# A change to a kernel

A Trainium2 kernel in raw Bass. Each change is traced through the code before it is run; then its result is given, and at the end why.

## The inputs

From the reference program:

~~~python
kernel_name = 'mk_decoder_postln_d1_seqx_r4_4fc5f6'
~~~

The reference program's inputs, by name, type and shape:

~~~text
x: float32 [2, 512, 1024]
ctx_4096: float32 [2, 1024, 1024]
L0_attn_wq: float32 [4096, 1024]
L0_attn_wk: float32 [1024, 1024]
L0_attn_wv: float32 [1024, 1024]
L0_attn_wo: float32 [1024, 4096]
L0_xattn_x1_scale: float32 [1]
L0_xattn_x1_zp: float32 [1]
L0_xattn_x2_scale: float32 [1]
L0_xattn_x2_zp: float32 [1]
L0_ffn_w_gate: float32 [2752, 1024]
L0_ffn_w_up: float32 [2752, 1024]
L0_ffn_w_down: float32 [1024, 2752]
~~~

## The kernel

This version passes the check below. Parts that the changes do not touch are left out, as marked.

~~~python
from contextlib import ExitStack
import concourse.bass as bass
from concourse import mybir
F32 = mybir.dt.float32
F32R = mybir.dt.float32r
BF16 = mybir.dt.bfloat16
U32 = mybir.dt.uint32
U8 = mybir.dt.uint8
I32 = mybir.dt.int32
ALU = mybir.AluOpType
ACT = mybir.ActivationFunctionType
AX_X = mybir.AxisListType.X
P = 128
BATCH, SEQ, DM = 2, 512, 1024
TOK = BATCH * SEQ
TILES = TOK // P
TPB = SEQ // P
DC = DM // P
HQ, HKV, HD = 32, 8, 128
GROUP = HQ // HKV
UNITS = GROUP * BATCH
# ... lines 22 to 41 left out
QUADS = (HQ + 2 * HKV) // 2
KH = DC // 2
# ... lines 44 to 52 left out
FIRST_SLOT = 5
G1, G2, G3, G4, G5, G6, G7 = range(7)
G_FIRST, G_LAST = 2, FC - 2
def wait(engine, semaphore, count):
    if not isinstance(count, int) or count > 0:
        engine.wait_ge(semaphore, count)
def build(nc, x_rows, x_cols, w_att, ctx_rows, x1_scale, x1_zp, x2_scale, x2_zp, w_gu, w_down, out):
    with ExitStack() as stack:
        def sem(name):
            return stack.enter_context(nc.semaphore(name))
# ... lines 63 to 73 left out
        ident_bf = place("ident_bf", [P, P], BF16)
# ... lines 75 to 150 left out
        x_q = place("x_q", [P, 2, DM], BF16, at_t + 8192)
        x2_whole = place("x2_whole", [P, DC, P], F32, at_t + 20480)
        ctx_sum = place("ctx_sum", [P, BATCH, DM], F32, at_r4 + 32768)
        x_qt = place("x_qt", [P, 2, DC, P], BF16, at_r4 + 40960)
        at_x = xo_at[PA11]
        xt_h = place("xt_h", [P, DC, TOK], F32R, at_x)
        xt_l = place("xt_l", [P, DC, TOK], F32R, at_x + 32768)
# ... lines 158 to 168 left out
        xb_h = place("xb_h", [P, DC, SEQ], F32R, fast(48))
        xb_l = place("xb_l", [P, DC, SEQ], F32R, fast(64))
# ... lines 171 to 175 left out
        xb_raw = place("xb_raw", [P, DC, SEQ], F32, fast(144 - 8))
# ... lines 177 to 205 left out
        def bank(i):
            return ps[:, i, :]
# ... lines 208 to 255 left out
        exp_done = sem("exp_done")
        inverted = sem("inverted")
        p_normed = sem("p_normed")
        pt_done = sem("pt_done")
        p_high = sem("p_high")
        p_low = sem("p_low")
        p_masked = sem("p_masked")
        pv_done = sem("pv_done")
        o_high = sem("o_high")
        o_low = sem("o_low")
        wo_done = sem("wo_done")
        y_added = sem("y_added")
        ctx_loaded = [sem("ctx_loaded0"), sem("ctx_loaded1")]
        ctx_scaled = sem("ctx_scaled")
        ctx_rounded = sem("ctx_rounded")
        ctx_quant = sem("ctx_quant")
        sum_done = sem("sum_done")
        sum_ready = sem("sum_ready")
        ln_step = [sem(f"ln_step{k}") for k in range(3)]
        ln_var = [sem(f"ln_var{k}") for k in range(3)]
        ln_root = [sem(f"ln_root{k}") for k in range(3)]
        ln_scale = [sem(f"ln_scale{k}") for k in range(3)]
        ln_done = [sem(f"ln_done{k}") for k in range(3)]
        x_scaled_done = sem("x_scaled_done")
# ... lines 280 to 286 stand in the diff
        x1_moved = sem("x1_moved")
        cross_done = sem("cross_done")
        cross_added = sem("cross_added")
        x2_turned = sem("x2_turned")
        x2_copied = sem("x2_copied")
        x2_low = sem("x2_low")
        sizes_ready = sem("sizes_ready")
        sample_loaded = sem("sample_loaded")
        size_step = sem("size_step")
        fr_loaded = [sem("fr_loaded0"), sem("fr_loaded1")]
        fu_made = sem("fu_made")
        fu_checked = sem("fu_checked")
        fu_added = sem("fu_added")
        fu_kept = [sem("fu_kept0"), sem("fu_kept1")]
        misfit_found = sem("misfit_found")
        misfit_row = sem("misfit_row")
        misfit_sum = sem("misfit_sum")
        path_chosen = sem("path_chosen")
        stored = sem("stored")
        one_path = [sem(f"one_path{k}") for k in range(38)]
        of_fast = iter(one_path)
        x2_kept = next(of_fast)
        x2_back = [next(of_fast), next(of_fast)]
# ... lines 310 to 363 left out
        k_rows = nc.dram_tensor("k_rows", (HKV, BATCH, P, SEQ), F32).ap()
        v_rows = nc.dram_tensor("v_rows", (HKV, BATCH, P, SEQ), F32).ap()
        q_rows = nc.dram_tensor("q_rows", (HKV, GROUP, BATCH, P, SEQ), F32).ap()
        wo_high = nc.dram_tensor("wo_high", (HKV + 1, GROUP, P, DM), F32).ap()
        wo_low = nc.dram_tensor("wo_low", (HKV + 1, GROUP, P, DM), F32).ap()
# ... lines 369 to 372 left out
        def contexts(g, j, first, last):
            if not first and not last and j in (1, 3):
                return [(g * 2 + (j // 2 - 2), j // 2, g)]
            if last and 1 <= j <= 4:
                k = 2 * (HKV - 2) + j - 1
# ... lines 378 to 449 left out
        OUT_BLOCKS = HKV * 2 * TILES
        TILE_ADDED = [OUT_BLOCKS - 13, OUT_BLOCKS - 12] + [OUT_BLOCKS - 14 + 2 * t for t in range(2, TILES)]
        S1, Z1, S2, Z2, R1, R2, S12, NZ2S, NZ1S, KNZ2, SIZE_G, SIZE_U, SIZE_D, INV_G, INV_U, INV_D, SIZE_G128, SIZE_D128, TOP, TOP128, UNROUND, RAISE, FULL = range(23)
        u_gu = nc.dram_tensor("u_gu", (FC + 10, 2, P, DM), F32).ap()
        u_dn = nc.dram_tensor("u_dn", (FC + 3, P, DM), BF16).ap()
        x2_rows = nc.dram_tensor("x2_rows", (TILES, P, DM), F32).ap()
        def is_down(s):
            return s >= EARLY_GU if s < EARLY else (s - EARLY) % UNITS >= 6
        def size_of(s):
            return 2 if is_down(s) else s % 2
        def tile_of(g, s, gu, dn, gu_lead=0, lead=0):
            if s < EARLY:
                return dn[FC - EARLY_D + s - EARLY_GU + lead] if is_down(s) else gu[FC - 1 + gu_lead, s]
            j = s - EARLY
            if is_down(s):
                return dn[g * 2 + (j - 8 + lead)]
            return gu[g * 3 + (j // 2 - 3 + gu_lead), j % 2]
        def place_of(s):
            return s % 2 + (2 if s >= EARLY else 0)
        def unit_at(s):
            return f_down[place_of(s)] if is_down(s) else f_unit[place_of(s)]
        def early_tile(n, k):
            if n < UNITS_FROM or n >= UNITS_FROM + len(EARLY_STEPS) or k not in EARLY_STEPS[n - UNITS_FROM]:
                return None
            before = EARLY_STEPS[:n - UNITS_FROM]
            return sum(len(steps) for steps in before) + EARLY_STEPS[n - UNITS_FROM].index(k)
# ... lines 476 to 481 stand in the diff
        U_STEPS = 2
        def g_count(n):
            return n - (G_FIRST - 1)
        def g_at(n, k):
            if isinstance(n, int) and n == G_LAST:
                return n * 7 - 15 + (G1, G6, G2, G7, G4, G5, None, G3).index(k) + 1
            if isinstance(n, int) and n == G_LAST - 1 and k == G3:
                return g_at(G_LAST, G5) + 1
            if isinstance(n, int) and n == G_FIRST and k != G3:
                return (G1, G6, G2, G7, G5, G4).index(k) + 1
            return n * 7 + ((G1, G6, None, G2, G7, G5, G4).index(k) - 14 if k != G3 else -5)
        def s_count(n, k):
            return n * 4 + (k + 1 - 4 * G_FIRST)
        S3_SLOT, S2_SLOT, S1_SLOT, S4_SLOT = range(4)
        def sum_place(parity, k):
            return {S3_SLOT: parity, S2_SLOT: 2, S1_SLOT: 3, S4_SLOT: 4 + parity}[k]
        def g_bank(n, k):
            first = 4 if n % 2 == 0 else 0
            return bank(first + {G1: 0, G2: 0, G6: 1, G7: 1, G5: 2, G3: 2, G4: 3}[k])
        def g_weight(parity, k):
            if k in (G1, G2, G4):
                half = 0 if k == G1 else 1
# ... lines 504 to 536 left out
        def _(sp):
            def quad_source(n, row):
                if n < HKV:
                    return w_att[2 * n % HKV + row, n // (HKV // 2)]
                head = 2 * (n - HKV) + row
                return w_att[head // GROUP, 2 + head % GROUP]
            def quad_rows(n, row, b):
                if n < HKV:
                    return (k_rows, v_rows)[n // (HKV // 2)][2 * n % HKV + row, b]
                head = 2 * (n - HKV) + row
# ... lines 547 to 624 left out
            def slot(g, j, first, last):
# ... lines 626 to 645 left out
                if not first and j in (0, 2):
                    if last:
                        for odd in range(2):
                            load_context(2 * (HKV - 2) + j + odd, odd)
# ... lines 650 to 701 left out
                        keep_head(head // GROUP, head % GROUP + e, e, head + e + 1)
                        if head + 2 < HQ:
                            load_head((head + 2) // GROUP, (head + 2) % GROUP + e, e, None)
            keep_tile(None, EARLY - 1)
            for j in range(UNITS):
                slot(0, j, True, False)
            wait_kept(QUADS)
            for j in range(UNITS):
                slot(1, j, False, False)
            with sp.Fori(2, HKV - 1) as g:
                for j in range(UNITS):
                    slot(g, j, False, False)
            for j in range(UNITS):
                slot(HKV - 1, j, False, True)
            def load_chunk(n, e):
                for i in range(2):
                    sp.dma_start(plain(gq[e][:, i, :]), u_gu[n + 10, i]).then_inc(gq_loaded[e], 16)
            def load_next(n, e):
                sp.wait_ge(g_done, g_at(n - 2, G4))
                sp.wait_ge(ws_made, s_count(n, S4_SLOT) - 8)
                load_chunk(n, e)
            def keep_x2(t):
                sp.wait_ge(ln_done[1], t + 1)
# ... lines 725 to 731 stand in the diff
            path = choose(sp)
# ... lines 733 to 738 stand in the diff
                        sp.wait_ge(x2_turned, t)
                        sp.wait_ge(x2_kept, 16 * (t + 1))
                        load_chunk(e, e)
                sp.wait_ge(x2_kept, 16 * TILES)
                sp.wait_ge(whole_done, 7)
                load_chunk(2, 0)
                sp.wait_ge(whole_done, 9)
                load_chunk(3, 1)
                sp.wait_ge(early_added, 4)
                sp.wait_ge(u_product, EARLY_UNITS)
                with sp.Fori(2, D_NEAR + 2) as r:
                    for odd in range(2):
                        load_next(r * 2 + odd, odd)
                    load_down(r - 2)
                with sp.Fori(D_NEAR + 2, G_LAST // 2) as r:
                    for odd in range(2):
                        load_next(r * 2 + odd, odd)
                load_next(G_LAST, 0)
                sp.wait_ge(g_done, g_at(G_LAST, G2))
                for c in range(D_NEAR, FC - 1):
                    sp.dma_start(d_far[:, c - D_NEAR, :], u_dn[c + 3]).then_inc(ud_late[(c - D_NEAR) // 8], 16)
                sp.dma_start(d_far[P - REST:P, FC - 1 - D_NEAR, :], u_dn[FC - 1 + 3][0:REST, :]).then_inc(ud_late[1], 16)
                sp.dma_start(d_far[0:P - REST, FC - 1 - D_NEAR, :], u_dn[FC - 1 + 3][REST:P, :]).then_inc(ud_late[1], 16)
                sp.wait_ge(g_done, g_at(G_LAST, G4))
                for t in range(TILES):
                    sp.dma_start(rows2[:, t, :], x2_rows[t]).then_inc(x2_back[t // TPB], 16)
                for t in range(TILES):
                    sp.wait_ge(ln_done[2], t + 1)
# ... lines 767 to 772 stand in the diff
                    for i in range(2):
                        sp.wait_ge(f_low, c * 2 + (i - 1))
                        sp.dma_start(w_raw[:, i, :], w_gu[c, i]).then_inc(f_loaded[i], 16)
                for part in range(2):
                    for i in range(2):
                        if part == 0:
                            sp.wait_ge(f_low, 2 * FC - 1 + i)
                        else:
                            sp.wait_ge(d_low, FC - 1 + i)
                        sp.dma_start(w_raw[:, i, :], w_down[i]).then_inc(d_loaded[i], 16)
                    with sp.Fori(1, FC // 2) as c:
                        for i in range(2):
                            sp.wait_ge(d_low, c * 2 + (part * FC + i - 1))
                            sp.dma_start(w_raw[:, i, :], w_down[c * 2 + i]).then_inc(d_loaded[i], 16)
                for t in range(TILES):
                    sp.wait_ge(rows_done, t + 1)
                    sp.dma_start(out[t], resid[:, t, :]).then_inc(stored, 16)
                sp.wait_ge(stored, 16 * TILES)
        @block.tensor
        def _(pe):
            def plain_product(k, x_block, into, w, start, stop):
                xh, xl = x_operand(x_block)
                pe.wait_ge(w_low, block_count(0, w))
# ... lines 796 to 854 left out
            def turn_probs(g, j):
# ... lines 856 to 860 left out
                wait(pe, p_low, n)
# ... lines 862 to 864 left out
            def values(g, j):
# ... lines 866 to 879 left out
                last.then_inc(pv_done, 1)
            def turn_values(g, b):
                pe.wait_ge(v_loaded, g * BATCH * 16 + (b * 16 + 16))
                wait(pe, p_low, g * UNITS + b * GROUP)
# ... lines 884 to 910 left out
            def out_tile(t):
                if t == TPB:
                    pe.wait_ge(o_low, HKV * UNITS)
# ... lines 914 to 917 left out
            def slot_of(g, j, first, last):
                early = first and j < 6
                scores(g, j)
                if early:
                    for event in SLOT_PRODUCTS[j]:
                        product(*late_product(event))
                else:
                    out_slot(g, j, 0, last)
                if not first or j >= 2:
                    values(g, j - 2)
                if not first or j >= 1:
                    turn_probs(g, j - 1)
                if not early:
                    out_slot(g, j, 1, last)
                if j % GROUP == 0:
                    turn_values(g, j // GROUP)
            def sum_context(b, half):
                pe.wait_ge(ctx_quant, (b + 1) * KC)
                pe.wait_ge(cur_copied, HKV * UNITS)
                pe.wait_ge(merged, HKV * UNITS)
                wait(pe, sum_ready, b)
                for c in range(KC):
                    last = pe.matmul(bank(2 + half), ones_bf[:, :],
# ... lines 941 to 957 stand in the diff
                    pe.wait_ge(sum_ready, 1)
                    pe.wait_ge(path_chosen, 1)
                wait(pe, shift_ready, t)
                for c in range(KC):
                    last = pe.matmul(bank(5)[:, 0:1], x_qt[:, t % 2, c, :], ones_bf[:, 0:1],
                                     start=(c == 0), stop=(c == KC - 1))
                last.then_inc(rows_summed, 1)
                wait(pe, cross_added, t)
                for half in range(NH):
                    for c in range(KC):
                        last = pe.matmul(bank(half), x_qt[:, t % 2, c, :],
                                         ctx_quantised((t // TPB) * KC + c)[:, half * HALF:(half + 1) * HALF],
                                         start=(c == 0), stop=(c == KC - 1))
                last.then_inc(cross_done, 1)
            def turn_x2(t, general):
                pe.wait_ge(ln_done[1], t + 1)
                wait(pe, x2_copied, t if general else min(t, TPB))
                if not general:
                    wait(pe, x2_taken, t - TPB)
                if t == 0:
                    pe.wait_ge(sum_ready, BATCH)
                for c in range(DC):
                    last = pe.transpose(bank(2 + c // 4)[:, (c % 4) * P:(c % 4 + 1) * P],
                                        resid[:, t, c * P:(c + 1) * P], ident[:, :])
                last.then_inc(x2_turned, 1)
            def slot(i, general=False):
                if i + 2 < TILES:
# ... lines 985 to 992 stand in the diff
            plain_product(1, X11, 7, PS1, True, False)
            plain_product(2, X12, 1, PA11, True, False)
            plain_product(3, X12, 6, PS1, True, False)
            plain_product(4, X21, 0, PA12, False, True)
            plain_product(5, X21, 7, PA22, False, True)
            plain_product(6, X22, 1, PA12, False, True)
            plain_product(7, X22, 6, PA22, False, True)
            for i in FIRST_ORDER:
                product(1, i, True)
            with pe.Fori(1, HQ // 4 + 1) as r:
                for odd in range(2):
                    for i in PRODUCTS:
                        product(r * 2 + odd, i)
            for n in range(HQ // 2 + HEADS_FROM, QUADS - 2):
                for i in PRODUCTS:
                    product(n, i)
            pe.wait_ge(consts, CONSTS)
            for j in range(UNITS):
                slot_of(0, j, True, False)
            with pe.Fori(1, HKV - 1) as g:
                for j in range(UNITS):
                    slot_of(g, j, False, False)
            g = HKV - 1
# ... lines 1016 to 1029 left out
            for i in range(2, FIRST_SLOT):
# ... lines 1031 to 1093 left out
            def gate_up(pair, m):
# ... lines 1095 to 1099 left out
                for k in range(2):
                    w = 2 * i + k
                    for c in range(DC):
# ... lines 1103 to 1107 left out
                        last = pe.matmul(dst, wl, xt_h[:, c, rows], start=False, stop=(c == DC - 1))
# ... lines 1109 to 1114 left out
                    for half in range(NH):
                        if start:
                            if part == 0 and t == 0 and half == 0:
                                pe.wait_ge(v_done, 2 * FC)
                            if part == 1:
                                pe.wait_ge(dn_left if half == 0 else dn_right, t + 1)
                        cols = slice(half * HALF, (half + 1) * HALF)
                        pe.matmul(bank(t * NH + half), rows, w_h[:, slot, cols], start=start, stop=False)
                        last = pe.matmul(bank(t * NH + half), rows, w_l[:, slot, cols], start=False, stop=stop)
                    if stop:
                        last.then_inc(down_done, 1)
                if not stop:
                    last.then_inc(d_used, 1)
            path = choose(pe)
            with pe.If(path == 0):
                for i in range(FIRST_SLOT, TILES + 2):
                    slot(i)
                pe.wait_ge(y_added, OUT_BLOCKS)
                pe.wait_ge(x2_low, TPB)
                pe.wait_ge(gq_loaded[0], 32)
                first_half(6, gq[0][:, 0, :])
                first_half(7, gq[0][:, 1, :])
                slot(TILES + 2)
# ... lines 1138 to 1144 stand in the diff
                first_half(5, gq[1][:, 1, :])
                slot(TILES + 4)
                pe.wait_ge(cross_added, TILES)
                pe.wait_ge(jw_loaded, 16)
                first_half(0, jw)
                left_rest(4, gq[1][:, 0, :], 3)
                left_rest(5, gq[1][:, 1, :], 4)
                left_rest(0, jw, 5)
                pe.wait_ge(x2_taken, TPB)
                pe.wait_ge(t_low, 10)
                pe.wait_ge(u_silu, C0_LEFT + 1)
                right_product(6, gq[0][:, 0, :])
                pe.wait_ge(u_product, C0_LEFT + 1)
                right_product(7, gq[0][:, 1, :])
                right_product(2, gq[1][:, 0, :])
                right_product(3, gq[1][:, 1, :])
                pe.wait_ge(t_low, 11)
                pe.wait_ge(x2_taken, TPB + 1)
                chunk_of(2, 0, 64)
                chunk_of(3, 1, 64)
                with pe.Fori(2, G_LAST // 2 - 1) as r:
                    for odd in range(2):
                        chunk_of(r * 2 + odd, odd, r * 32 + 32)
                for n in (G_LAST - 2, G_LAST - 1):
                    chunk_of(n, n % 2, n // 2 * 32 + 32)
                n = G_LAST
                chunk_products(n, 0, n // 2 * 32 + 32, [(k, n, 0) for k in (G1, G6, G2, G7, G4, G5)] + [(G3, n - 1, 1)])
                pe.wait_ge(u_silu, left(n - 1) + 1)
                right_product(0, jw)
                chunk_products(n, 0, 0, [(G3, n, 0)])
                for t in range(2):
                    down_tile(t, t, True)
                with pe.Fori(1, TILES // 2) as r:
                    for k in range(2):
                        down_tile(r * 2 + k, k, False)
            with pe.Else():
# ... lines 1181 to 1187 stand in the diff
                for m in range(4):
                    gate_up(0, m)
                with pe.Fori(1, PAIRS) as pair:
                    for m in range(4):
                        gate_up(pair, m)
                for part in range(2):
                    off = part * (FC % 4)
                    for c in range(2):
                        down(part, c, (c + off) % 4, c == 0, False)
                    with pe.Fori(0, DN_TURNS) as r:
                        for k in range(4):
                            down(part, r * 4 + (2 + k), (2 + k + off) % 4, False, False)
                    for c in range(FC - 4, FC):
                        down(part, c, (c + off) % 4, False, c == FC - 1)
        @block.scalar
        def _(act):
            def x_split(block, c):
                x_arrived(act, block, c)
                act.activation(chunk(x_operand(block)[0], c), x_raw(block, c), ACT.Copy).then_inc(x_high, 1)
            def x_sum_split(i, c):
                act.wait_ge(x_sum, c + 1 if i == PS1 else KH + 3 * c + 1 + (PS3, PS2, PA22).index(i))
                act.activation(chunk(xo_h[i], c), chunk(xf_l[i], c), ACT.Copy).then_inc(x_high, 1)
            def plain_block(i, row, half, part):
                act.wait_ge(first_raw[part], 16)
                act.activation(wb_h[i][:, :], a_block(0, row, half), ACT.Copy).then_inc(w_high, 1)
            def plain_copy(k, into, dst):
                act.wait_ge(prod_done, 5 + k)
                act.activation(dst[:, :], bank(into), ACT.Copy).then_inc(c1_done, 1)
            def block_high(n, r, odd, i):
# ... lines 1217 to 1221 left out
                act.activation(wb_h[i][:, :], weight_source(odd, i), ACT.Copy).then_inc(w_high, 1)
            def first_sum(n):
                act.wait_ge(prod_done, product_count(n, PA11))
                act.wait_ge(c11_kept, n * 16)
                act.activation(c_1[:, :], prod_ps[PA11], ACT.Copy).then_inc(c1_done, 1)
            def first_corner(n):
                act.wait_ge(prod_done, product_count(n, PA12))
                act.wait_ge(sums_done, corner_count(n, S_3))
                act.activation(c_1[:, :], prod_ps[PA12], ACT.Copy).then_inc(c1_done, 1)
# ... lines 1231 to 1239 left out
            def query_high(g, j):
# ... lines 1241 to 1243 left out
                act.activation(q_h[:, j % 2, :], q_raw[:, :], ACT.Copy).then_inc(q_high, 1)
            def key_high(g, b):
                act.wait_ge(k_loaded, g * BATCH * 16 + (b * 16 + 16))
                wait(act, scores_done, g * UNITS + (b - 1) * GROUP)
                act.activation(k_h[b % BATCH][:, :], k_raw[:, :], ACT.Copy).then_inc(k_high, 1)
            def value_high(g, b):
                act.wait_ge(vt_done, g * BATCH + (b + 1))
                wait(act, pv_done, g * UNITS + (b - 1) * GROUP)
                act.activation(v_h[b][:, :, :], qt(turn_ps), ACT.Copy).then_inc(v_high, 1)
            def copy_current(g, j):
# ... lines 1254 to 1256 left out
                act.activation(prob[:, j % 2, 1:TPB, :], score_ps[:, 1:TPB, P:2 * P], ACT.Copy).then_inc(cur_copied, 1)
# ... lines 1258 to 1265 left out
            def probs_high(g, j):
# ... lines 1267 to 1269 left out
                act.activation(pt_h[:, :, :], qt(turn_ps), ACT.Copy).then_inc(p_high, 1)
            def sums_high(g, j):
                n = g * UNITS + j
                par, b, h = unit(j)
                act.wait_ge(pv_done, n + 1)
# ... lines 1275 to 1279 left out
                act.activation(o_h[b][:, h, :], o_ps, ACT.Copy).then_inc(o_high, 1)
            def head_high(n, e):
# ... lines 1282 to 1289 left out
                act.activation(wp_h[e][:, :], wp_raw[e][:, :], ACT.Copy).then_inc(wp_high, 1)
            def make_tile(g, s):
# ... lines 1292 to 1298 left out
                act.activation(unit_at(s)[:, :], f_raw[place_of(s)][:, :], ACT.Copy, scale=param(INV_G + size_of(s))).then_inc(fu_made, 1)
# ... lines 1300 to 1397 left out
                    query_high(0, 0)
            act.wait_ge(fu_kept[0], 16 * EARLY // 2)
            for j in range(UNITS):
                slot_of(0, j, True, False)
            with act.Fori(1, HKV - 1) as g:
                for j in range(UNITS):
                    slot_of(g, j, False, False)
            for j in range(UNITS):
                slot_of(HKV - 1, j, False, True)
            def root(k, t):
                act.wait_ge(ln_var[k], t + 1)
                act.activation(ln_of(k, t)[:, 15:16], ln_of(k, t)[:, 14:15], ACT.Sqrt).then_inc(ln_root[k], 1)
            def normed(k, t):
                act.wait_ge(ln_scale[k], t + 1)
                x = rows2 if k == 2 else resid
                act.activation(x[:, t, :], x[:, t, :], ACT.Identity, bias=ln_of(k, t)[:, 20:21],
                               scale=ln_of(k, t)[:, 19:20]).then_inc(ln_done[k], 1)
            def scale_rows(t):
                act.wait_ge(ln_done[0], t + 1)
                if t == 0:
                    act.wait_ge(misfit_row, 1)
                    for e in range(2):
                        act.wait_ge(fu_kept[e], 16 * U_TILES // 2)
# ... lines 1421 to 1431 stand in the diff
                act.activation(shift[:, t % 2, :], bank(5)[:, 0:1], ACT.Copy, scale=param(NZ2S)).then_inc(shift_ready, 1)
            def columns_high(t):
                act.wait_ge(x2_turned, t + 1)
                if t == 0:
                    act.wait_ge(ctx_quant, BATCH * KC)
                act.activation(xt_h[:, :, t * P:(t + 1) * P], ps[:, 2:4, :].rearrange("p a (c q) -> p (a c) q", q=P),
                               ACT.Copy)
            def columns_whole(t):
                wait(act, x2_low, t)
                act.activation(x2_whole[:, :, :], ps[:, 2:4, :].rearrange("p a (c q) -> p (a c) q", q=P),
                               ACT.Copy).then_inc(x2_copied, 1)
            def left_high(t):
                act.wait_ge(x2_turned, t + 1)
                if t == 0:
                    act.wait_ge(ctx_quant, BATCH * KC)
                act.activation(xb_h[:, :, t * P:(t + 1) * P], ps[:, 2:4, :].rearrange("p a (c q) -> p (a c) q", q=P),
                               ACT.Copy)
            def left_whole(t):
                act.activation(xb_raw[:, :, t * P:(t + 1) * P], ps[:, 2:4, :].rearrange("p a (c q) -> p (a c) q", q=P),
                               ACT.Copy).then_inc(x2_copied, 1)
            def right_high(t):
                act.wait_ge(x2_turned, t + 1)
                cols = slice((t - TPB) * P, (t - TPB + 1) * P)
                act.activation(x22_h[:, :, cols], bank(3).rearrange("p (c q) -> p c q", q=P), ACT.Copy).then_inc(x22_high, 1)
            def mixed_high(t, of, to, n, made):
                cols = slice((t - TPB) * P, (t - TPB + 1) * P)
                act.wait_ge(t_made, (t - TPB) * 4 + made)
                act.activation(t_h[:, to * KH:(to + n) * KH, cols], t_f[:, of * KH:(of + n) * KH, cols], ACT.Copy).then_inc(t_high, 1)
            def keep_early(k, source):
                act.wait_ge(half_done, k + 1)
                if k == 0:
                    act.wait_ge(x_quant, TILES)
                dst = early[:, k, :] if k < 4 else c_j[:, :]
                act.activation(dst, bank(source), ACT.Copy).then_inc(early_kept, 1)
            def fast_slot(i):
                t = i - 5
                if i < TILES + 4:
                    root(1, i - 4)
                if i < TILES + 1:
                    normed(0, i - 1)
                if t < TPB:
                    left_high(t)
                else:
                    right_high(t)
                if i < TILES + 3:
# ... lines 1477 to 1484 stand in the diff
                if i == TILES + 4:
                    keep_early(2, 4)
                    keep_early(3, 5)
                if t < TPB:
                    left_whole(t)
                    if i < TILES:
                        root(0, i)
                    normed(1, i - 4)
                    return
                if i < TILES + 4:
                    normed(1, i - 4)
# ... lines 1496 to 1502 stand in the diff
            def slot(i):
                if 4 <= i < TILES + 4:
                    root(1, i - 4)
                if 1 <= i < TILES + 1:
                    normed(0, i - 1)
                if 5 <= i < TILES + 5:
                    columns_high(i - 5)
                if 3 <= i < TILES + 3:
# ... lines 1511 to 1518 stand in the diff
                    root(0, i)
                if 4 <= i < TILES + 4:
                    normed(1, i - 4)
            g = HKV - 1
            sums_high(g, 6)
            probs_high(g, 7)
            slot(0)
            sums_high(g, 7)
            for i in range(1, FIRST_SLOT):
                slot(i)
            def unit_silu(u, e, source):
                wait(act, u_signed, u - 1)
                act.activation(u_act[:, e, :], source, ACT.Silu, scale=param(SIZE_G128)).then_inc(u_silu, 1)
            def joined_silu(u, e, source):
                wait(act, u_signed, u - 1)
                act.activation(u_act[P - REST:P, e, :], source[0:REST, :], ACT.Silu,
                               scale=param(SIZE_G128)[0:REST, :]).then_inc(u_silu, 1)
            def unit_size(u, e):
                act.wait_ge(u_product, u + 1)
                act.activation(u_size[:, e, :], u_val[:, e, :], ACT.Abs)
                act.activation(u_act[:, e, :], u_val[:, e, :], ACT.Sign).then_inc(u_sized, 1)
            def unit_store(u, e, c, b):
# ... lines 1541 to 1546 left out
            def early_units():
                act.wait_ge(whole_done, 1)
                act.wait_ge(cross_done, TILES)
# ... lines 1550 to 1569 left out
            def keep_p1(n, parity):
                act.wait_ge(g_done, g_at(n, G1))
                wait(act, u3_made, g_count(n) - 1)
                act.activation(c_p1[:, :], g_bank(parity, G1), ACT.Copy).then_inc(p1_kept, 1)
# ... lines 1574 to 1633 left out
            def gate_act_pair(pair, last):
                for m in range(4):
                    gate_act(pair, m)
                    if m >= 2 and not last:
                        for i in range(2):
                            act.wait_ge(f_loaded[i], pair * 32 + (32 + 16 * (m - 2) + 16))
                            act.activation(w_h[:, 2 * (m - 2) + i, :], w_raw[:, i, :], ACT.Copy).then_inc(f_high, 1)
            def down_high(part, c, i, slot, fresh):
# ... lines 1642 to 1651 left out
                act.activation(w_h[:, slot, :], w_raw[:, i, :], ACT.Copy).then_inc(d_high, 1)
# ... lines 1653 to 1656 left out
            def copy_left(part, t):
# ... lines 1658 to 1660 left out
                act.activation(dn_v[:, t, 0:HALF], bank(t * NH), ACT.Copy).then_inc(dn_left, 1)
# ... lines 1662 to 1665 left out
            with act.If(path == 0):
                for i in range(FIRST_SLOT, TILES + 5):
# ... lines 1668 to 1688 left out
            with act.Else():
                for i in range(FIRST_SLOT, TILES + 5):
                    slot(i)
                act.wait_ge(wo_done, OUT_BLOCKS)
                for c in range(2):
                    for i in range(2):
                        act.wait_ge(f_loaded[i], c * 16 + 16)
                        act.activation(w_h[:, 2 * c + i, :], w_raw[:, i, :], ACT.Copy).then_inc(f_high, 1)
# ... lines 1697 to 1719 left out
        def _(pool):
# ... lines 1721 to 1735 left out
            pool.tensor_copy(ident_bf[:, :], ident[:, :]).then_inc(consts, 1)
# ... lines 1737 to 1756 left out
            def mask_probs(g, j):
                n = g * UNITS + j
                pool.wait_ge(p_low, n + 1)
                wait(pool, pv_done, n)
# ... lines 1761 to 1782 left out
            for i in PRODUCTS:
                behind(2, 0, i)
            with pool.Fori(1, HQ // 4 + 1) as r:
                for odd in range(2):
                    for i in PRODUCTS:
                        behind(r * 2 + (odd + 1), 1 - odd, i)
                        if i in (PS2, PA22):
                            head_low(r * 2 + odd, int(i == PA22))
            for n in range(HQ // 2 + HEADS_FROM, QUADS - 4):
                for i in PRODUCTS:
                    behind(n + 1, (n + 1) % 2, i)
            for n in range(QUADS - 4, QUADS - 2):
                for i in PRODUCTS:
                    behind(n + 1, (n + 1) % 2, i)
                if n == QUADS - 4:
                    key_low(0, 0)
                    query_low(0, 0)
            for j in range(UNITS):
                slot_of(0, j, True, False)
            with pool.Fori(1, HKV - 1) as g:
                for j in range(UNITS):
                    slot_of(g, j, False, False)
            for j in range(UNITS):
# ... lines 1806 to 1812 stand in the diff
                cols = slice((t - TPB) * P, (t - TPB + 1) * P)
                pool.wait_ge(t_high, (t - TPB) * 3 + high)
                pool.wait_ge(t_made, (t - TPB) * 4 + made)
                pool.tensor_tensor(t_l[:, of * KH:(of + n) * KH, cols], t_f[:, of * KH:(of + n) * KH, cols],
                                   plain(t_h[:, to * KH:(to + n) * KH, cols]), ALU.subtract).then_inc(t_low, 1)
            def slot(i, general):
                if not general and 6 <= i < TPB + 6:
                    cols = slice((i - 6) * P, (i - 5) * P)
                    pool.wait_ge(x2_copied, i - 5)
                    pool.tensor_tensor(xb_l[:, :, cols], xb_raw[:, :, cols], plain(xb_h[:, :, cols]),
                                       ALU.subtract).then_inc(x2_low, 1)
                if not general and TPB + 6 <= i < TILES + 6:
                    t = i - 6
                    mixed_low(t, T1L, T1H, 1, 1, 2)
                    mixed_low(t, T2L, T2H, 1, 2, 4)
                    if t < TILES - 1:
                        mixed_low(t, T3L, T3H, 2, 3, 4)
                if general and 6 <= i < LOW_BY_POOL + 6:
                    rows = slice((i - 6) * P, (i - 5) * P)
                    pool.wait_ge(x2_copied, i - 5)
                    pool.tensor_tensor(xt_l[:, :, rows], x2_whole[:, :, :], xt_h[:, :, rows].bitcast(F32),
                                       ALU.subtract).then_inc(x2_low, 1)
                if 2 <= i < TILES + 2:
# ... lines 1836 to 1845 left out
            mask_probs(HKV - 1, 7)
            for i in range(2, FIRST_SLOT + 1):
                quantise_rows(i - 2)
                slot(i, False)
            def rest_of_slots(end, general):
                for i in range(FIRST_SLOT + 1, end):
# ... lines 1852 to 1914 left out
            with pool.Else():
                rest_of_slots(max(LOW_BY_POOL + 6, TILES + 3), True)
                pool.wait_ge(cross_done, TILES)
# ... lines 1918 to 1930 left out
        def _(dve):
# ... lines 1932 to 2032 left out
            def probs_low(g, j):
                dve.wait_ge(p_high, g * UNITS + (j + 1))
                dve.tensor_tensor(pt_l[:, :, :], qt(turn_ps), plain(pt_h[:, :, :]), ALU.subtract).then_inc(p_low, 1)
# ... lines 2036 to 2183 left out
            with dve.Fori(1, HKV - 1) as g:
                for j in range(UNITS):
                    slot_of(g, j, False, False)
            for j in range(UNITS):
                slot_of(HKV - 1, j, False, True)
# ... lines 2189 to 2230 left out
            def cross_add(t):
                dve.wait_ge(cross_done, t + 1)
# ... lines 2233 to 2245 left out
            def mix_columns(t):
                s = t - TPB
                cols = slice(s * P, (s + 1) * P)
                raw1, raw2 = xb_raw[:, 0:KH, cols], xb_raw[:, KH:DC, cols]
# ... lines 2250 to 2303 left out
            g = HKV - 1
# ... lines 2305 to 2313 left out
            for i in range(1, FIRST_SLOT):
# ... lines 2315 to 2332 left out
                                         scalar=param(SIZE_U)[REST:P, :], in1=u_act[P - REST:P, e, :],
                                         op0=ALU.mult, op1=ALU.mult).then_inc(u_product, 1)
            def unit_truncate(u, e):
                sizes = u_size[:, e, :]
                def then(k, instruction):
                    instruction.then_inc(u_step, 1)
                    dve.wait_ge(u_step, u * U_STEPS + k)
                dve.wait_ge(u_sized, u + 1)
                halves = sizes.bitcast(U32)
                then(1, dve.tensor_scalar(sizes, sizes, 0.25, HALVES - 0.25, ALU.max, ALU.add))
                then(2, dve.tensor_scalar(halves, halves, 1, 1, ALU.logical_shift_right, ALU.logical_shift_left))
                dve.scalar_tensor_tensor(out=sizes, in0=sizes, scalar=HALVES, in1=u_act[:, e, :], op0=ALU.subtract,
                                         op1=ALU.mult).then_inc(u_signed, 1)
            def early_add(k, source):
                whole = {0: 6, 1: 7, 2: 8, 3: 9, 4: 10}[k]
                dst = early[:, k, :] if k < 4 else c_j[:, :]
                dve.wait_ge(whole_done, whole)
                dve.wait_ge(early_kept, k + 1)
                dve.tensor_tensor(dst, bank(source), dst, ALU.add).then_inc(early_added, 1)
            def early_units():
                dve.wait_ge(whole_done, 2)
                dve.wait_ge(cross_done, TILES)
                dve.wait_ge(x1_columns, TILES)
# ... lines 2356 to 2362 stand in the diff
                early_add(0, 6)
                early_add(1, 7)
                unit_truncate(J_LEFT, 0)
                dve.wait_ge(early_added, 2)
                unit_product(C0_RIGHT, 1, early[:, 1, :])
                early_add(2, 2)
                early_add(3, 3)
                unit_truncate(C0_RIGHT, 1)
                dve.wait_ge(early_added, 4)
                unit_product(C1_RIGHT, 0, early[:, 3, :])
            def second_sum2(n, parity):
                dve.wait_ge(g_done, g_at(n, G6))
                dve.wait_ge(p1_kept, g_count(n))
                wait(dve, u_silu, right(n) - 3)
                dve.tensor_tensor(c_u2[:, parity, :], g_bank(parity, G6), c_p1[:, :], ALU.add).then_inc(u2_made, 1)
            def third_sum2(n, parity):
                dve.wait_ge(g_done, g_at(n, G7))
                dve.tensor_tensor(c_u3[:, :], g_bank(parity, G7), c_p1[:, :], ALU.add).then_inc(u3_made, 1)
            def right_up(n, parity, dst):
                dve.wait_ge(g_done, g_at(n, G5))
                dve.wait_ge(u3_made, g_count(n))
                dve.tensor_tensor(dst[:, :], g_bank(parity, G5), c_u3[:, :], ALU.add).then_inc(up_right, 1)
            def left_up(n, parity, dst):
# ... lines 2386 to 2501 left out
            with dve.If(path == 0):
                for i in range(FIRST_SLOT, TILES + 5):
# ... lines 2504 to 2526 left out
            with dve.Else():
                for i in range(FIRST_SLOT, TILES + 5):
# ... lines 2529 to 2541 left out
def kernel(x, ctx_4096, L0_attn_wq, L0_attn_wk, L0_attn_wv, L0_attn_wo, L0_xattn_x1_scale, L0_xattn_x1_zp,
# ... lines 2543 to 2549 left out
    def by_depth(w):
        n = w.shape[0] // P
        return w.reshape(n, P, DC, P).transpose(0, 3, 2, 1).reshape(n, P, DM)
    q_tiles = by_depth(wq).reshape(HKV, GROUP, P, DM)
    k_tiles = by_depth(wk).reshape(HKV, 1, P, DM)
    v_tiles = by_depth(wv).reshape(HKV, 1, P, DM)
    o_tiles = wo.T.reshape(HKV, GROUP, P, DM)
    pad = ((0, FC * P - FFN), (0, 0))
    arrays = {
        "x_rows": x.reshape(TILES, P, DM),
        "x_cols": x.reshape(TOK, DM).T.reshape(DC, P, TOK),
# ... lines 2561 to 2576 left out
~~~

## The check

Each version is built for the chip and then run in the instruction-level simulator with its race detector on. The run must end, and the outputs must be finite and agree with the reference within bounds. A version can fail by a data race, a semaphore race, a deadlock, NaN or inf, wrong values, a read of memory that it has not written, or a refusal by the build. The simulator fills memory that was never written with NaN and refuses most reads of bytes that still belong to an earlier tile.

## Change 1, to the kernel above

~~~diff
--- before.py
+++ after.py
@@ -280,7 +280,6 @@
         x_rounded = sem("x_rounded")
         x_quant = sem("x_quant")
         xq_turned = sem("xq_turned")
-        xq_ready = sem("xq_ready")
         rows_summed = sem("rows_summed")
         shift_ready = sem("shift_ready")
         x1_columns = sem("x1_columns")
@@ -476,6 +475,7 @@
         def param(i):
             return prm[:, i:i + 1]
         CONSTS = 10
+        XQ_DMA = 16
         DN_TURNS = (FC - 6) // 4
         assert FC % 4 == 2 and DN_TURNS == TPB
         PAIRS = FC // 2
@@ -725,7 +725,15 @@
                 sp.dma_start(x2_rows[t], resid[:, t, :]).then_inc(x2_kept, 16)
             def load_down(c):
                 sp.dma_start(d_near[:, c, :], u_dn[c + 3]).then_inc(ud_loaded, 16)
+            def turn_rows(t):
+                sp.wait_ge(x_quant, t + 1)
+                if t == 0:
+                    sp.wait_ge(pv_done, HKV * UNITS)
+                wait(sp, cross_done, t - 1)
+                sp.dma_start(x_qt[:, t % 2, :, :], x_q[:, t % 2, :], transpose=True).then_inc(xq_turned, 16)
             keep_tile(HKV - 1, EARLY + UNITS - 1)
+            for t in range(FIRST_SLOT - 1):
+                turn_rows(t)
             sp.wait_ge(wo_done, OUT_BLOCKS)
             for e in range(2):
                 sp.wait_ge(fu_kept[e], 16 * U_TILES // 2)
@@ -733,6 +741,8 @@
             with sp.If(path == 0):
                 sp.dma_start(plain(jw[:, :]), u_gu[FC - 1 + 10, 0]).then_inc(jw_loaded, 16)
                 for t in range(TILES):
+                    if t + FIRST_SLOT - 1 < TILES:
+                        turn_rows(t + FIRST_SLOT - 1)
                     keep_x2(t)
                     if t in (2, 4):
                         e = t // 2 - 1
@@ -767,6 +777,8 @@
                     sp.dma_start(out[t], rows2[:, t, :]).then_inc(stored, 16)
                 sp.wait_ge(stored, 16 * TILES)
             with sp.Else():
+                for t in range(FIRST_SLOT - 1, TILES):
+                    turn_rows(t)
                 for i in range(2):
                     sp.dma_start(w_raw[:, i, :], w_gu[0, i]).then_inc(f_loaded[i], 16)
                 with sp.Fori(1, FC) as c:
@@ -941,17 +953,8 @@
                                      ctx_quantised(b * KC + c)[:, half * HALF:(half + 1) * HALF],
                                      start=(c == 0), stop=(c == KC - 1))
                 last.then_inc(sum_done, 1)
-            turned_bf = bank(4).bitcast(BF16)
-            def turn_quantised(t):
-                pe.wait_ge(x_quant, t + 1)
-                if t == 0:
-                    pe.wait_ge(p_low, HKV * UNITS)
-                wait(pe, xq_ready, t)
-                for c in range(DC):
-                    last = pe.transpose(turned_bf[:, c * P:(c + 1) * P], x_q[:, t % 2, c * P:(c + 1) * P], ident_bf[:, :])
-                last.then_inc(xq_turned, 1)
             def cross(t):
-                pe.wait_ge(xq_ready, t + 1)
+                pe.wait_ge(xq_turned, t * XQ_DMA + XQ_DMA)
                 if t == 0:
                     pe.wait_ge(o_low, HKV * UNITS)
                     pe.wait_ge(y_added, OUT_BLOCKS - 12)
@@ -985,8 +988,6 @@
                     out_tile(i + 2)
                 if 5 <= i < TILES + 5:
                     turn_x2(i - 5, general)
-                if 2 <= i < TILES + 2:
-                    turn_quantised(i - 2)
                 if 3 <= i < TILES + 3:
                     cross(i - 3)
             plain_product(0, X11, 0, PA11, True, False)
@@ -1138,7 +1139,7 @@
                 left_rest(6, gq[0][:, 0, :], 1)
                 left_rest(7, gq[0][:, 1, :], 2)
                 slot(TILES + 3)
-                pe.wait_ge(xq_ready, TILES)
+                pe.wait_ge(p_low, HKV * UNITS)
                 pe.wait_ge(shift_ready, TILES)
                 pe.wait_ge(gq_loaded[1], 32)
                 first_half(4, gq[1][:, 0, :])
@@ -1181,7 +1182,7 @@
                 for i in range(FIRST_SLOT, TILES + 5):
                     slot(i, True)
                 pe.wait_ge(y_added, OUT_BLOCKS)
-                pe.wait_ge(xq_ready, TILES)
+                pe.wait_ge(p_low, HKV * UNITS)
                 pe.wait_ge(shift_ready, TILES)
                 pe.wait_ge(cross_added, TILES)
                 pe.wait_ge(x2_low, TILES)
@@ -1421,11 +1422,6 @@
                 wait(act, x_quant, t - 1)
                 act.activation(x_scaled[:, t % 2, :], resid[:, t, :], ACT.Relu,
                                bias=param(Z1), scale=param(R1)).then_inc(x_scaled_done, 1)
-            def copy_turned(t):
-                act.wait_ge(xq_turned, t + 1)
-                wait(act, cross_done, t - 1)
-                act.activation(x_qt[:, t % 2], bank(4).bitcast(BF16).rearrange("p (c q) -> p c q", c=DC),
-                               ACT.Copy).then_inc(xq_ready, 1)
             def row_shift(t):
                 act.wait_ge(rows_summed, t + 1)
                 wait(act, x1_moved, t - 1)
@@ -1477,8 +1473,6 @@
                     row_shift(i - 3)
                 if i < TILES + 1:
                     scale_rows(i - 1)
-                if i < TILES + 2:
-                    copy_turned(i - 2)
                 if i == TILES + 2:
                     keep_early(0, 6)
                     keep_early(1, 7)
@@ -1496,7 +1490,7 @@
                 mixed_high(t, T1L, T1H, 1, 1)
                 mixed_high(t, T2L, T2H, 1, 2)
                 if i == TILES + 4:
-                    act.wait_ge(xq_turned, TILES)
+                    act.wait_ge(xq_turned, TILES * XQ_DMA)
                     keep_early(4, 0)
                     act.activation(ln[:, 0, 21:22], ln[:, 0, 20:21], ACT.Silu)
                 mixed_high(t, T3L, T3H, 2, 4)
@@ -1511,8 +1505,6 @@
                     row_shift(i - 3)
                 if 1 <= i < TILES + 1:
                     scale_rows(i - 1)
-                if 2 <= i < TILES + 2:
-                    copy_turned(i - 2)
                 if 5 <= i < TILES + 5:
                     columns_whole(i - 5)
                 if i < TILES:
@@ -1806,7 +1798,7 @@
                 slot_of(HKV - 1, j, False, True)
             def quantise_rows(t):
                 pool.wait_ge(x_rounded, t + 1)
-                wait(pool, xq_turned, t - 1)
+                wait(pool, xq_turned, (t - 1) * XQ_DMA)
                 pool.tensor_scalar(x_q[:, t % 2, :], x_scaled[:, t % 2, :], 1.0, -(ROUND + CENTRE), ALU.mult,
                                    ALU.add).then_inc(x_quant, 1)
             def mixed_low(t, of, to, n, high, made):
@@ -2356,7 +2348,7 @@
                 unit_product(C0_LEFT, 0, bank(7))
                 dve.wait_ge(whole_done, 4)
                 unit_product(C1_LEFT, 1, bank(5))
-                dve.wait_ge(xq_turned, TILES)
+                dve.wait_ge(xq_turned, TILES * XQ_DMA)
                 unit_truncate(C0_LEFT, 0)
                 joined_product(J_LEFT, 0, bank(0))
                 unit_truncate(C1_LEFT, 1)
~~~

### Trace

1. The diff in order.
 - `xq_ready` is dropped. `XQ_DMA = 16` is added.
 - SP gains `turn_rows(t)`: waits on `x_quant`, `pv_done` (t = 0) and `cross_done`, then a transposing DMA from `x_q[:, t % 2, :]` to `x_qt[:, t % 2, :, :]` that adds 16 to `xq_turned`. Turns 0 to 3 stand before the path choice. Turns 4 to 7 stand in each branch.
 - PE loses `turn_quantised`, its use of bank 4, and its slot call. `cross(t)` waits for `xq_turned` at 16t + 16.
 - Two PE waits on `xq_ready` become `p_low, HKV * UNITS`.
 - ACT loses `copy_turned` and both calls. One wait becomes `TILES * XQ_DMA`.
 - Pool's `quantise_rows(t)` waits for `(t - 1) * XQ_DMA`. DVE's `early_units` waits for 128.

2. Operand legality. The source is BF16 [128, 1024] in SBUF. The destination is BF16 [128, 8, 128] in SBUF at `at_r4 + 40960`. The issuer is SP. The Trainium skill's page on DMA asks for HWDGE, a 2-byte dtype, an SBUF destination, a partition count that is a multiple of 16 and 32-byte alignment. The slices are 2048 bytes apart. The base offset `at_r4` is not printed. PE produced `x_qt[q, t%2, c, p] = x_q[p, c*128+q]`. A DMA transpose of [128, 1024] in 128-column blocks gives the same picture if the builder takes the 3-D destination. The Trainium skill does not say how that shape is read, so a small doubt stays for the build.

3. Is a second transposing stream in flight? Only SP issues `transpose=True` in the printed lines. One stream needs no cross-stream wait.

4. PSUM bank 4. Old users were the transposes and ACT's copy. The new code leaves the bank idle after `turn_ps`, which DVE reads last in `probs_low` before adding to `p_low`. PE's `wait_ge(p_low, HKV * UNITS)` stands before `first_half(4, ...)` and in the Else branch. This closes: the last reader of the turn bank is counted by `p_low`.

5. Does the SP queue deadlock? Turn 0 needs `x_quant` 1 and all of `pv_done`, with no later SP work behind either in the printed lines. Turn 3 needs `x_quant` 4 and `cross_done` 2. Pool's `quantise_rows(3)` is at i = 5 of `range(2, FIRST_SLOT + 1)`, before the branch. PE's `cross(1)` is in slot 4, also before the branch. `cross(0)` waits for `path_chosen` 1. Its incrementing line is left out, but SP's printed lines up to `choose(sp)` contain no increment of it. `wo_done` comes from PE out tiles, none of which waits for SP's later work in the printed lines.

6. In the fast branch, the trip t = 0 issues turn 4 (needs `cross_done` 3, which is `cross(2)` in slot 5) and then `keep_x2(0)`. The trip t = 3 issues turn 7 (needs `cross_done` 6, which is `cross(5)` in slot 8). Slot 8 also has `turn_x2(3)`, which waits for `ln_done[1]` and `x2_copied`, not for `x2_kept`. In the Else branch turns 4 to 7 precede the `w_raw` loads. ACT's first use of `f_loaded` comes after its slots. No cycle appears.

7. Reuse of `x_qt`. Turn t overwrites half t % 2, last read by `cross(t - 2)`. `wait(sp, cross_done, t - 1)` at t = 2 asks for 1, which is `cross(0)`. That is the right count. The earlier tenants of the region at t = 0 are in lines left out.

8. What does one value of `xq_turned` mean? It is now a DMA semaphore, shared by all eight transposes. The skill's DMA page says each participating engine posts its own +1, that completion is not FIFO per issuing engine, and that two DMAs in flight on one semaphore can let a wait for 16(k+1) pass before DMA k has landed. The question is whether DMA t + 1 can be issued while DMA t is in flight.

9. First trips. SP issues turn 0 after `x_quant` 1 and `pv_done`. Turn 1 waits for `x_quant` 2, and its `cross_done` count is 0, so that wait is skipped. `quantise_rows(1)` waits for `xq_turned` at 0, also skipped. Neither condition asks for turn 0 to be finished. Turns 0 and 1 can therefore both be in flight. PE's `cross(0)` waits for 16. That 16 can be, for example, 12 increments of turn 0 and 4 of turn 1, with part of `x_qt[:, 0]` not landed.

10. A middle trip, turn 4. It needs `x_quant` 5 and `cross_done` 3. `quantise_rows(4)` asks for `xq_turned` 48, turns 0 to 2. `cross_done` 3 is `cross(2)`, which asks for 48 as well. Turn 3 is covered by nothing, so turns 3 and 4 overlap and `cross(3)`, waiting for 64, is ambiguous. The last trip repeats it: turn 7 needs 96 through both paths and turn 6 may be open, while `cross(6)` waits for 112.

11. Could another chain order them? `scale_rows(t + 1)` on ACT stands behind `row_shift(t - 1)`, hence behind `cross(t - 1)`, not `cross(t)`. The SP queue only orders issue, since `turn_rows` has no wait on `xq_turned`. DVE and Pool slot lines that round the rows are left out. A `cross_add(t)` placed before the rounding of tile t + 1 would close the gap, and no printed line shows it.

12. How do the printed SP streams handle this? `gq_loaded`, `fu_kept`, `fr_loaded`, `ctx_loaded` and `f_loaded` are each split in two by parity. `x2_kept` is waited on at 48 and 80, when exactly 3 and 5 DMAs have been issued. The old `xq_turned` was a PE count, completed in order, so a single semaphore served. The new one keeps depth two without a parity split.

13. Pool's wait has the same fault. `quantise_rows(2)` waits for 16 before overwriting `x_q[:, 0]`, and turns 0 and 1 may both supply it. The waits for 128 on ACT and DVE are sound, since all eight DMAs are needed.

14. Weighing. The bank, the queue order and the buffer reuse come out in order as far as printed. The transposing operand's shape is a lesser build risk, and a left-out DVE order or a simulator that completes one queue's DMAs in order would let the version through. The fault met first is the shared DMA semaphore with two transposes in flight, at `pe.wait_ge(xq_turned, t * XQ_DMA + XQ_DMA)` for t = 0. The forecast is a semaphore race.

Verdict before the run: it fails with a semaphore race (chance of passing: 31 in 100).

### Result

The version failed with a semaphore race.

~~~text
SemaphoreRace: SP (I-1080) increments semaphore 192:xq_turned from 16 to 32 and is not ordered after PE (I-4171)'s wait for it >= 16, which can be met by SP (I-1078) (incremented it to 16) and also by this update: on hardware the wait may pass after either.
~~~

## Trying a fix

Step 9 found this: I-1078 is turn 0, I-1080 turn 1 on SP, and I-4171 is `cross(0)` on PE waiting for 16. One wait before each issue orders turn 1 behind the counted increments, and also covers `quantise_rows` (step 13) without another semaphore.

~~~diff
--- before.py
+++ after.py
@@ -731,4 +731,5 @@
                     sp.wait_ge(pv_done, HKV * UNITS)
                 wait(sp, cross_done, t - 1)
+                wait(sp, xq_turned, t * XQ_DMA)
                 sp.dma_start(x_qt[:, t % 2, :, :], x_q[:, t % 2, :], transpose=True).then_inc(xq_turned, 16)
             keep_tile(HKV - 1, EARLY + UNITS - 1)
~~~

Before turn t, SP waits for 16t, so all earlier transposes have landed and every count of `xq_turned` names a fixed set of them. The wait asks only for DMAs already issued, so it adds no deadlock cycle. What remains is a second fault that the race hid: the picture the transposing DMA leaves in `x_qt`, or an ordering in left-out lines that leaned on `copy_turned`. A pass is the likelier outcome. Chance of passing: 77 in 100.

The patched version passed the check.

The run confirms that `wait(sp, xq_turned, t * XQ_DMA)` ends the race and that no second fault stood behind it in the check; the patched version was not run on a chip. "One wait before each issue" holds from turn 1: at turn 0 the count is 0 and skipped. The patch cures the fault with more order than needed, giving up the overlap of neighbouring transposes. A semaphore per parity, with every wait on `xq_turned` recounted, would keep it.

## Why change 1 failed

A later increment is safe for a wait if it is ordered after that wait or after the increments counted; turn 1 had neither. The reason is in step 8: the up to 16 engines of one DMA finish independently. A chip could be harmed: `cross(0)` could read a half of `x_qt` that has not fully landed (not run). Before the change, PE transposes raised `xq_turned` in program order, and `cross` waited on ACT's `xq_ready`.

The trace in hindsight. The forecast was right. Steps 8 and 9 decided it: the `cross_done` wait is skipped at turn 1, and the wait for `x_quant` 2 does not ask for turn 0. Recounting 48 and 64 for turns 3 and 4, and 96 and 112 for turns 6 and 7, agrees with the code. Step 11 rested on left-out DVE and Pool lines; the message shows that they give no order for the first pair. Step 2's doubt about the transposing operand is settled for build and simulator, since the patched version keeps it and passed. Step 13's second fault, Pool's wait for 16 in `quantise_rows(2)`, is gone there, since turn 1 is now issued only after turn 0 has landed.

To carry over. When a compute engine's counted semaphore becomes a DMA's, check for each wait whether the next DMA on that semaphore can be issued while neither the wait has passed nor the counted DMAs have landed; a double-buffered stream that keeps two in flight and waits for each alone needs one semaphore per slot.
